# A change to a kernel

A Trainium2 kernel in raw Bass. Each change is traced through the code before it is run; then its result is given, and at the end why.

## The inputs

From the reference program:

~~~python
kernel_name = 'mk_seq_preln_d1_jaxref_r8_b6d8a0'
~~~

The reference program's inputs, by name, type and shape:

~~~text
L0_attn_x: float32 [16, 512, 128]
L0_attn_wq: float32 [128, 128]
L0_attn_wk: float32 [128, 128]
L0_attn_wv: float32 [128, 128]
L0_attn_wo: float32 [128, 128]
L0_ffn_wqkv: float32 [2, 128, 1536]
L0_ffn_q_scale: float32 [2, 64]
L0_ffn_k_scale: float32 [2, 64]
L0_ffn_wo: float32 [2, 512, 128]
L0_ffn_ln_g: float32 [2, 128]
L0_ffn_ln_b: float32 [2, 128]
L0_ffn_w1: float32 [2, 128, 682]
L0_ffn_b1: float32 [2, 682]
L0_ffn_w2: float32 [2, 341, 128]
L0_ffn_b2: float32 [2, 128]
~~~

## The kernel

This version passes the check below. Parts that the changes do not touch are left out, as marked.

~~~python
from contextlib import ExitStack
import numpy as np
import concourse.bass as bass
from concourse import mybir
ALU = mybir.AluOpType
ACT = mybir.ActivationFunctionType
AX = mybir.AxisListType
F32 = mybir.dt.float32
BF16 = mybir.dt.bfloat16
P = 128
B, S, D = 16, 512, 128
NT = S // P
LANES = 2
PAIRS = B // LANES
EPS = 1e-5
H1, E1 = 16, 8
VW = E1 + 1
SPLIT = 3
QK_ROWS = SPLIT * SPLIT * E1
ROWS = QK_ROWS + SPLIT
SEG = {0: (0, 512), 1: (512, 384), 2: (1024, 256), 3: (896, 128)}
SCORES = 1280
SCALE1 = float(1.0 / np.sqrt(E1))
L = 2
H2, E2, WIN = 8, 64, 64
INNER = H2 * E2
PAIR2 = H2 // 2
KEYS = WIN + P
UNITS = NT * PAIR2
HID = int(D * 4 * 2 / 3)
CH = [(0, 128), (128, 128), (256, HID - 256)]
NEG = -3.0e38
DVE_ORDER = 174
class Next:
    def __init__(self, i):
        self.i = i
    def __mul__(self, n):
        return self.i * n + n
class Signal:
    def __init__(self, nc, ctx, name, n=1, uses=1):
        self.sem = [ctx.enter_context(nc.semaphore(f"{name}_{z}")) for z in range(LANES)]
        self.n, self.uses = n, uses
    def at(self, i, k=1, use=0):
        return i * (self.uses * self.n) + use * self.n + k
class Landed:
    def __init__(self, nc, ctx, name, n=1):
        self.sem = ctx.enter_context(nc.semaphore(name))
        self.n = n
    def before(self, i):
        return i * (16 * self.n)
    def now(self, i):
        return i * (16 * self.n) + 16 * self.n
class Chain:
    def __init__(self, nc, ctx, name, per_pair):
        self.sem = ctx.enter_context(nc.semaphore(name))
        self.per_pair, self.count = per_pair, 0
    def mark(self, ins):
        ins.then_inc(self.sem, 1)
        self.count += 1
        return self.count
    def wait(self, eng, i, mark):
        eng.wait_ge(self.sem, i * self.per_pair + mark)
    def link(self, eng, i, ins):
        self.wait(eng, i, self.mark(ins))
def build(nc, t, out):
    with ExitStack() as ctx:
        def sb(name, shape, dt=F32):
            return ctx.enter_context(nc.sbuf_tensor(name, shape, dt))
        def signal(name, n=1, uses=1):
            return Signal(nc, ctx, name, n, uses)
        def landed(name, n=1):
            return [Landed(nc, ctx, f"{name}{z}", n) for z in range(LANES)]
        ident = sb("ident", [P, P])
        identb = sb("identb", [P, P], BF16)
        causal = sb("causal", [P, P], BF16)
        causal_t = sb("causal_t", [P, P], BF16)
# ... lines 77 to 93 left out
        X = [sb(f"X{z}", [P, NT, D]) for z in range(LANES)]
        Z = [sb(f"Z{z}", [P, NT, D]) for z in range(LANES)]
        XN = [sb(f"XN{z}", [P, NT, D]) for z in range(LANES)]
        ZT = [sb(f"ZT{z}", [P, S]) for z in range(LANES)]
# ... lines 98 to 105 left out
        nmax = [sb(f"nmax{z}", [P, NT, H1]) for z in range(LANES)]
        nres = [sb(f"nres{z}", [P, NT, H1]) for z in range(LANES)]
        nparts = [sb(f"nparts{z}", [P, NT, P], BF16) for z in range(LANES)]
# ... lines 109 to 113 left out
        U = [m[:, 0:512] for m in mix]
        MG = [m[:, 512:1024].rearrange("p (t c) -> p t c", t=NT) for m in mix]
        NMT = [m[:, 1024:1280].bitcast(BF16) for m in mix]
        QT = [sb(f"QT{z}", [P, 2, PAIR2, P]) for z in range(LANES)]
        VPB = [sb(f"VPB{z}", [P, 3, PAIR2, P]) for z in range(LANES)]
# ... lines 119 to 125 left out
        QA = [a[:, 0:4096].bitcast(BF16).rearrange("p (h s) -> p h s", h=H1) for a in arr]
        KA = [a[:, 4096:8192].bitcast(BF16).rearrange("p (h s) -> p h s", h=H1) for a in arr]
        SQ = [a[:, 0:1024].rearrange("p (w c) -> p w c", w=2) for a in arr]
        RC = [a[:, 1024:2048].rearrange("p (w c) -> p w c", w=2) for a in arr]
        RS = [a[:, 2048:3072].rearrange("p (w c) -> p w c", w=2) for a in arr]
        QR = [a[:, 3072:4096].rearrange("p (w c) -> p w c", w=2) for a in arr]
        PR = [a[:, 4096:4864].rearrange("p (b h c) -> p b h c", b=2, h=2) for a in arr]
        PM = [a[:, 6144:6656].rearrange("p (b c) -> p b c", b=2) for a in arr]
        PP = [a[:, 6656:6912].rearrange("p (b c) -> p b c", b=2) for a in arr]
        PT = [a[:, 4864:5632].rearrange("p (b c) -> p b c", b=2) for a in arr]
        OT = [a[:, 5632:6144].rearrange("p (j q) -> p j q", j=PAIR2) for a in arr]
# ... lines 137 to 139 left out
        PT1 = [p[:, :].rearrange("p (b c) -> p b c", b=4) for p in prob]
        KT = [p[:, 0:PAIR2 * (WIN + S)].rearrange("p (j s) -> p j s", j=PAIR2) for p in prob]
        V2 = [p[:, 2304:3328].rearrange("p (b c) -> p b c", b=2) for p in prob]
        XT = [p[:, 4608:5120] for p in prob]
        G = [p[:, 2048:2048 + 3 * S].rearrange("p (c s) -> p c s", c=3) for p in prob]
        XN_next = [p[:, 3584:4096].rearrange("p (t d) -> p t d", t=NT) for p in prob]
        XT_next = [p[:, 4096:4608] for p in prob]
        ps = ctx.enter_context(nc.psum_tensor("ps", [P, 8, 512], F32))
        bank = [[ps[:, 4 * z + n, :] for n in range(4)] for z in range(LANES)]
        region = [ps[:, 4 * z:4 * z + 3, :].rearrange("p b c -> p (b c)") for z in range(LANES)]
        parts_dram = [nc.dram_tensor(f"parts{z}", (2, SPLIT * E1, H1 * S), BF16, kind="Internal").ap()
                      for z in range(LANES)]
        consts = ctx.enter_context(nc.semaphore("consts"))
        made = ctx.enter_context(nc.semaphore("made"))
        tables = ctx.enter_context(nc.semaphore("tables"))
# ... lines 155 to 168 left out
        v1_ready = signal("v1_ready")
# ... lines 170 to 174 left out
        parts = signal("parts", n=2)
        stored = [landed("stored_q"), landed("stored_k")]
        laid = landed("laid", 2 * SPLIT + 1)
        scored = signal("scored", n=H1)
        maxed = signal("maxed", n=H1)
        nm_parts = signal("nm_parts")
        nm_tr = signal("nm_tr")
        nmt_ready = signal("nmt_ready")
        nm_laid = landed("nm_laid", SPLIT)
        scored_t = signal("scored_t", n=H1)
        exped = signal("exped", n=H1)
        pv_done = signal("pv_done", n=H1 // 2)
# ... lines 187 to 229 left out
        N_CONST = 17
        N_MADE = 5 * LANES + 1
        block = ctx.enter_context(nc.Block())
        @block.sync
        def _(sp):
# ... lines 235 to 247 left out
            for l in range(L):
                for c, (c0, w) in enumerate(CH):
                    sp.dma_start(w2[0:w, l, c, :], t["w2"][l, c0:c0 + w, :]).then_inc(consts, 16)
                sp.dma_start(rot[:, l, :, :, :], t["rot"]).then_inc(consts, 16)
                for n in range(4):
                    sp.dma_start(scl[:, l, n, :],
                                 t["scl"][l:l + 1, n, :].to_broadcast([P, E2])).then_inc(consts, 16)
            def load_next(batches):
                for z in range(LANES):
                    sp.dma_start(X_next[z], t["x"][batches[z]].rearrange("(t p) d -> p t d", p=P)).then_inc(
                        x_next_in[z].sem, 16)
            def lay_out(n):
                for z in range(LANES):
                    for w in range(2):
                        sp.wait_ge(parts.sem[z], parts.at(n, w + 1))
                        sp.dma_start(parts_dram[z][w].rearrange("(a p) (h s) -> (p h) a s", a=SPLIT, h=H1),
                                     qkp[z][:, w, :, :]).then_inc(stored[w][z].sem, 16)
                for z in range(LANES):
                    for w in range(2):
                        sp.wait_ge(stored[w][z].sem, stored[w][z].now(n))
                        for a in range(SPLIT):
                            r0 = a * SPLIT * E1
# ... lines 270 to 273 left out
                            else:
                                src = parts_dram[z][1]
                                dst = KA[z][r0:r0 + SPLIT * E1, :, :]
                            sp.dma_start(dst, src).then_inc(laid[z].sem, 16)
                    sp.dma_start(KA[z][QK_ROWS:ROWS, :, :], t["ones"]).then_inc(laid[z].sem, 16)
            load_next(list(range(LANES)))
            lay_out(0)
            with sp.Fori(0, PAIRS) as i:
                row = [sp.snap(i * LANES + z) for z in range(2 * LANES)]
                for z in range(LANES):
                    sp.dma_start(X[z][:, :, :],
                                 t["x"][row[z]].rearrange("(t p) d -> p t d", p=P)).then_inc(x_in[z].sem, 16)
                for z in range(LANES):
                    sp.wait_ge(nmt_ready.sem[z], nmt_ready.at(i, 1))
                    for a in range(SPLIT):
                        sp.dma_start(QA[z][QK_ROWS + a:QK_ROWS + a + 1, :, :],
                                     NMT[z][a * H1:(a + 1) * H1, :]).then_inc(nm_laid[z].sem, 16)
                for z in range(LANES):
                    sp.wait_ge(x1_ready.sem[z], x1_ready.at(i, 1))
                load_next(row[LANES:])
                lay_out(Next(i))
                for z in range(LANES):
                    batch = row[z]
                    sp.wait_ge(fin.sem[z], fin.at(i, 1))
                    sp.dma_start(out[batch].rearrange("(t p) d -> p t d", p=P),
                                 XN[z][:, :, :]).then_inc(y_out[z].sem, 16)
            for z in range(LANES):
                sp.wait_ge(y_out[z].sem, 1 + 16 * PAIRS)
                sp.wait_ge(laid[z].sem, laid[z].now(PAIRS))
        @block.tensor
        def _(pe):
            pe.wait_ge(consts, 16 * (N_CONST + L * 8))
            pe.wait_ge(made, N_MADE)
            def turn(dst, src, n=NT):
                for tt in range(n):
                    last = pe.transpose(dst[:, tt * P:(tt + 1) * P], src(tt), ident[:, :])
                return last
            def next_turn(n):
                for z in range(LANES):
                    pe.wait_ge(next_ln.sem[z], next_ln.at(n, 1))
                    turn(bank[z][0], lambda tt: XN_next[z][:, tt, :]).then_inc(next_tr.sem[z], 1)
            def next_project(n, w):
                for z in range(LANES):
                    if w:
                        pe.wait_ge(roped.sem[z], roped.at(n, 1))
                    else:
                        pe.wait_ge(next_xt.sem[z], next_xt.at(n, 1))
                    for m in range(2):
                        mm = pe.matmul(bank[z][m], w1st[:, 2 * w + m, :], XT_next[z], start=True, stop=True)
                    mm.then_inc(proj.sem[z], 1)
            def next_values(n):
                for z in range(LANES):
                    pe.wait_ge(roped.sem[z], roped.at(n, 2))
                    for tt in range(NT):
                        mm = pe.matmul(bank[z][0][:, tt * P:(tt + 1) * P], XT_next[z][:, tt * P:(tt + 1) * P],
                                       w1st[:, 4, :], start=True, stop=True)
                    mm.then_inc(v1_done.sem[z], 1)
            next_turn(0)
            next_project(0, 0)
            next_project(0, 1)
            next_values(0)
            with pe.Fori(0, PAIRS) as i:
                for h in range(H1):
                    for z in range(LANES):
                        if h == 0:
                            pe.wait_ge(v1_ready.sem[z], v1_ready.at(i, 1))
                            pe.wait_ge(laid[z].sem, laid[z].now(i))
                        else:
                            pe.wait_ge(maxed.sem[z], maxed.at(i, h))
                        for r in range(NT):
                            qt = NT - 1 - r
                            c0, w = SEG[r]
                            pe.matmul(region[z][:, c0:c0 + w], QA[z][0:QK_ROWS, h, qt * P:(qt + 1) * P],
                                      KA[z][0:QK_ROWS, h, 0:w], start=True, stop=False)
                            last = pe.matmul(region[z][:, c0 + w - P:c0 + w], identb[:, :], causal[:, :],
                                             start=False, stop=True)
                        last.then_inc(scored.sem[z], 1)
                for z in range(LANES):
                    pe.wait_ge(nm_parts.sem[z], nm_parts.at(i, 1))
                    tp = bank[z][3][:, 0:256].bitcast(BF16)
                    for tt in range(NT):
                        last = pe.transpose(tp[:, tt * P:(tt + 1) * P],
                                            nparts[z][:, tt, :], identb[:, :])
                    last.then_inc(nm_tr.sem[z], 1)
                def values(j):
                    for z in range(LANES):
                        if j == 0:
                            pe.wait_ge(nmt_ready.sem[z], nmt_ready.at(i, 1))
                        elif j % 2 == 0:
                            pe.wait_ge(mg_ready.sem[z], mg_ready.at(i, j // 2))
                        pe.wait_ge(exped.sem[z], exped.at(i, 2 * j + 2))
                    for kt in range(NT):
                        c0, w = SEG[kt]
                        for z in range(LANES):
                            for s in range(2):
                                h = 2 * j + s
                                q0 = 32 * ((h + 2 * z) % 4)
                                last = pe.matmul(bank[z][3][q0:q0 + 32, kt * P:S],
                                                 V1[z][:, kt, h * VW:h * VW + 32],
                                                 PT1[z][:, h % 4, c0:c0 + w], start=(kt == 0), stop=(kt == NT - 1))
                            if kt == NT - 1:
                                last.then_inc(pv_done.sem[z], 1)
                def heads_out(g):
                    for z in range(LANES):
                        pe.wait_ge(u_ready.sem[z], u_ready.at(i, g + 1))
                        turn(bank[z][3], lambda tt: U[z][:, tt * P:(tt + 1) * P]).then_inc(u_tr.sem[z], 1)
                for h in range(H1):
                    for z in range(LANES):
                        if h == 0:
                            pe.wait_ge(maxed.sem[z], maxed.at(i, H1))
                            pe.wait_ge(nm_laid[z].sem, nm_laid[z].now(i))
                        else:
                            pe.wait_ge(exped.sem[z], exped.at(i, h))
                        for kt in range(NT):
                            c0, w = SEG[kt]
                            pe.matmul(region[z][:, c0:c0 + w], KA[z][0:ROWS, h, kt * P:(kt + 1) * P],
                                      QA[z][0:ROWS, h, kt * P:S], start=True, stop=False)
                            last = pe.matmul(region[z][:, c0:c0 + P], identb[:, :], causal_t[:, :],
                                             start=False, stop=True)
                        last.then_inc(scored_t.sem[z], 1)
                    if h % 2 == 0 and h >= 2:
                        values(h // 2 - 1)
                    if h % 4 == 1 and h >= 5:
                        heads_out(h // 4 - 1)
                values(H1 // 2 - 1)
                heads_out(3)
                for z in range(LANES):
                    pe.wait_ge(mg_ready.sem[z], mg_ready.at(i, 4))
                    pe.wait_ge(exped.sem[z], exped.at(i, H1))
                    turn(bank[z][0], lambda tt: MG[z][:, tt, :]).then_inc(tr_done.sem[z], 1)
                for z in range(LANES):
                    pe.wait_ge(xt_ready.sem[z], xt_ready.at(i, 1, 0))
                    for tt in range(NT):
                        last = pe.matmul(bank[z][1][:, tt * P:(tt + 1) * P], XT[z][:, tt * P:(tt + 1) * P],
                                         w1st[:, 5, :], start=True, stop=True)
                    last.then_inc(wo_done.sem[z], 1)
                def project_qk(l, tt):
                    for z in range(LANES):
                        if tt == 0:
                            pe.wait_ge(zt_ready.sem[z], zt_ready.at(i, 1, l))
                        else:
                            pe.wait_ge(kt_ready.sem[z], kt_ready.at(i, tt, l))
                            pe.wait_ge(qt_ready.sem[z], qt_ready.at(i, tt, l))
                        for n in range(2):
                            mm = pe.matmul(bank[z][n], ZT[z][:, tt * P:(tt + 1) * P],
                                           wqkv[:, l, n * INNER:(n + 1) * INNER], start=True, stop=True)
                        mm.then_inc(qk_done.sem[z], 1)
                def project_v(l, tt):
                    for z in range(LANES):
                        pe.wait_ge(q_rot.sem[z], q_rot.at(i, tt + 1, l))
                        pe.wait_ge(squared.sem[z], squared.at(i, tt + 1, l))
                        pe.matmul(bank[z][0], ZT[z][:, tt * P:(tt + 1) * P], wqkv[:, l, 2 * INNER:3 * INNER],
                                  start=True, stop=True).then_inc(v_done.sem[z], 1)
                def turn_q(l, tt):
                    for z in range(LANES):
                        pe.wait_ge(q_ready.sem[z], q_ready.at(i, tt + 1, l))
                        pe.wait_ge(rot_done.sem[z], rot_done.at(i, tt + 1, l))
                        if tt >= 2:
                            pe.wait_ge(z_acc.sem[z], z_acc.at(i, tt - 1, l))
                        turn(bank[z][1], lambda j: QR[z][:, 0, j * P:(j + 1) * P]).then_inc(q_tr.sem[z], 1)
                def turn_k(l, tt):
                    for z in range(LANES):
                        pe.wait_ge(k_ready.sem[z], k_ready.at(i, tt + 1, l))
                        pe.wait_ge(v2_ready.sem[z], v2_ready.at(i, tt + 1, l))
                        turn(bank[z][0], lambda j: QR[z][:, 1, j * P:(j + 1) * P]).then_inc(k_tr.sem[z], 1)
                def scores(l, u):
                    tt, j = u // PAIR2, u % PAIR2
# ... lines 441 to 483 left out
                def merge(l, tt):
                    for z in range(LANES):
                        pe.wait_ge(ot_ready.sem[z], ot_ready.at(i, PAIR2 * (tt + 1), l))
                        if tt + 2 < NT:
                            pe.wait_ge(rot_done.sem[z], rot_done.at(i, tt + 3, l))
                        for j in range(PAIR2):
                            mm = pe.matmul(bank[z][1][:, 0:D], OT[z][:, j, :], wo2[:, l, j, :],
                                           start=(j == 0), stop=(j == PAIR2 - 1))
                        mm.then_inc(wo2_done.sem[z], 1)
# ... lines 493 to 568 left out
        def _(v):
# ... lines 570 to 598 left out
            def normalise(n, z, dst, pieces, which, use=0):
                (_, mv, _, rstd), _, root, done = which
                v.wait_ge(root.sem[z], root.at(n, 1, use))
                for tt in range(NT):
                    c = 0
                    for piece in pieces(z, tt):
                        w = piece.shape[-1]
                        ins = v.tensor_scalar(dst[z][:, tt, c:c + w], piece, mv[z][:, tt, 0:1],
                                              rstd[z][:, tt:tt + 1], ALU.subtract, ALU.mult)
                        c += w
                ins.then_inc(done.sem[z], 1)
            next_x = lambda z, tt: [X_next[z][:, tt, :]]
            def next_moments(n, i):
                for z in range(LANES):
                    v.wait_ge(x_next_in[z].sem, x_next_in[z].now(n))
                moments(i, next_x, following)
            def next_normalise(n):
                for z in range(LANES):
                    normalise(n, z, XN_next, next_x, following)
            def next_rope(n, w):
                for z in range(LANES):
                    v.wait_ge(proj.sem[z], proj.at(n, w + 1))
                    v.tensor_tensor(rope_t[z][:, w, :], bank[z][0], cos1[:, :], ALU.mult)
                    v.tensor_tensor(rope_s[z][:, w, :], bank[z][1], sin1[:, :],
                                    ALU.mult).then_inc(roped.sem[z], 1)
            def next_sum(n, w):
                for z in range(LANES):
                    v.wait_ge(roped.sem[z], roped.at(n, w + 1))
                    v.tensor_tensor(rope_t[z][:, w, :], rope_t[z][:, w, :], rope_s[z][:, w, :],
                                    ALU.add).then_inc(rope_sum.sem[z], 1)
            def next_rest(n, w):
                for z in range(LANES):
                    v.wait_ge(part_hi.sem[z], part_hi.at(n, w + 1))
                    v.tensor_tensor(rope_s[z][:, w, :], rope_t[z][:, w, :], qkp[z][:, w, 0, :],
                                    ALU.subtract).then_inc(part_res.sem[z], 1)
            def next_low(n, w):
                for z in range(LANES):
                    v.wait_ge(part_mid.sem[z], part_mid.at(n, w + 1))
                    v.tensor_tensor(qkp[z][:, w, 2, :], rope_s[z][:, w, :], qkp[z][:, w, 1, :],
                                    ALU.subtract).then_inc(parts.sem[z], 1)
            next_moments(0, 0)
            next_normalise(0)
            for step in (next_rope, next_sum, next_rest, next_low):
                for w in range(2):
                    step(0, w)
            before_loop = chain.count
            with v.Fori(0, PAIRS) as i:
                for h in range(H1):
                    for z in range(LANES):
                        v.wait_ge(scored.sem[z], scored.at(i, h + 1))
                        for r in range(NT):
                            c0, w = SEG[r]
                            ins = v.tensor_reduce(nmax[z][:, NT - 1 - r, h:h + 1], region[z][:, c0:c0 + w], AX.X,
                                                  ALU.max, negate=True)
                        ins.then_inc(maxed.sem[z], 1)
                for z in range(LANES):
                    v.wait_ge(maxed.sem[z], maxed.at(i, H1))
                    chain.link(v, i, v.tensor_copy(nparts[z][:, :, 0:H1], nmax[z][:, :, :]))
                    chain.link(v, i, v.tensor_tensor(nres[z][:, :, :], nmax[z][:, :, :], nparts[z][:, :, 0:H1],
                                                     ALU.subtract))
                    chain.link(v, i, v.tensor_copy(nparts[z][:, :, 1 * H1:2 * H1], nres[z][:, :, :]))
                    v.tensor_tensor(nparts[z][:, :, 2 * H1:3 * H1], nres[z][:, :, :], nparts[z][:, :, 1 * H1:2 * H1],
                                    ALU.subtract).then_inc(nm_parts.sem[z], 1)
                for g in range(4):
                    for z in range(LANES):
                        v.wait_ge(u_tr.sem[z], u_tr.at(i, g + 1))
                        heads = bank[z][3].rearrange("p (t c e) -> p t c e", t=NT, c=4)
                        chain.link(v, i, v.reciprocal(rec1[z][:, :, :], heads[:, :, :, E1]))
                        for half in range(2):
                            c = (2 * half + 2 * z) % 4
                            dst = MG[z][:, :, (4 * g + 2 * half) * E1:(4 * g + 2 * half + 2) * E1]
                            ins = v.tensor_tensor(dst.rearrange("p t (c e) -> p t c e", c=2),
                                                  heads[:, :, c:c + 2, 0:E1],
                                                  rec1[z][:, :, c:c + 2].unsqueeze(3).to_broadcast([P, NT, 2, E1]),
                                                  ALU.mult)
                        ins.then_inc(mg_ready.sem[z], 1)
                for z in range(LANES):
                    v.wait_ge(x_in[z].sem, x_in[z].now(i))
                    v.wait_ge(wo_done.sem[z], wo_done.at(i, 1))
                    v.tensor_tensor(X[z][:, :, :].rearrange("p t d -> p (t d)"), bank[z][1],
# ... lines 679 to 684 left out
                def rotate(l, tt, w):
                    for z in range(LANES):
# ... lines 687 to 696 left out
                        for s in range(2):
                            o, n = 32 * s, 32 * (1 - s)
                            ins = v.tensor_tensor(
                                ds[:, :, o:o + 32], src[:, :, n:n + 32],
                                rot[:, l, 2 * w + 1, tt:tt + 1, o:o + 32].to_broadcast([P, H2, 32]), ALU.mult)
                        ins.then_inc((rot_done if w else q_rot).sem[z], 1)
                def norms(l, tt):
                    for z in range(LANES):
                        v.wait_ge(squared.sem[z], squared.at(i, tt + 1, l))
                        if tt:
                            v.wait_ge(inv_ready.sem[z], inv_ready.at(i, tt, l))
                        chain.link(v, i, v.tensor_reduce(
                            ss[z][:, :], SQ[z][:, :, :].rearrange("p w (h e) -> p (w h) e", e=E2), AX.X, ALU.add))
                        v.tensor_scalar(ss[z][:, :], ss[z][:, :], 1e-24, None, ALU.max).then_inc(ss_ready.sem[z], 1)
                def q_over(l, tt):
                    for z in range(LANES):
                        v.wait_ge(q_tr.sem[z], q_tr.at(i, tt + 1, l))
                        if tt:
                            v.wait_ge(s2_done.sem[z], s2_done.at(i, tt * PAIR2, l))
                        for s in range(2):
                            ins = v.tensor_copy(QT[z][s * E2:(s + 1) * E2, s, :, :],
                                                bank[z][1][s * E2:(s + 1) * E2, :].rearrange("p (j q) -> p j q", j=PAIR2))
                        ins.then_inc(qt_ready.sem[z], 1)
                def maxima(l, u):
                    tt, j, b = u // PAIR2, u % PAIR2, 2 * (u % 2)
                    for z in range(LANES):
                        v.wait_ge(s2_done.sem[z], s2_done.at(i, u + 1, l))
                        if j == 0:
                            v.wait_ge(inv_ready.sem[z], inv_ready.at(i, tt + 1, l))
                        chain.link(v, i, v.tensor_reduce(
                            nm2[z][:, b:b + 2], bank[z][2][:, 0:2 * KEYS].rearrange("p (h c) -> p h c", h=2),
                            AX.X, ALU.max, negate=True))
                        v.tensor_tensor(nb2[z][:, b:b + 2], nm2[z][:, b:b + 2], inv[z][:, tt % 2, 2 * j:2 * j + 2],
                                        ALU.mult).then_inc(nb2_ready.sem[z], 1)
# ... lines 731 to 745 left out
                def add_heads(l, tt):
                    for z in range(LANES):
                        v.wait_ge(wo2_done.sem[z], wo2_done.at(i, tt + 1, l))
                        v.tensor_tensor(Z[z][:, tt, :], bank[z][1][:, 0:D], Z[z][:, tt, :],
                                        ALU.add).then_inc(z_acc.sem[z], 1)
# ... lines 751 to 819 left out
        def _(a):
            a.wait_ge(consts, 16 * (N_CONST + L * 8))
            a.wait_ge(made, N_MADE)
            def next_x_over(n):
                for z in range(LANES):
                    a.wait_ge(next_tr.sem[z], next_tr.at(n, 1))
                    a.copy(XT_next[z], bank[z][0]).then_inc(next_xt.sem[z], 1)
            def next_high(n, w):
                for z in range(LANES):
                    a.wait_ge(rope_sum.sem[z], rope_sum.at(n, w + 1))
                    a.copy(qkp[z][:, w, 0, :], rope_t[z][:, w, :]).then_inc(part_hi.sem[z], 1)
            def next_middle(n, w):
                for z in range(LANES):
                    a.wait_ge(part_res.sem[z], part_res.at(n, w + 1))
                    a.copy(qkp[z][:, w, 1, :], rope_s[z][:, w, :]).then_inc(part_mid.sem[z], 1)
            def next_v_over(n):
                for z in range(LANES):
                    a.wait_ge(v1_done.sem[z], v1_done.at(n, 1))
                    a.copy(V1[z][:, :, 0:H1 * VW].rearrange("p t (h e) -> p t h e", h=H1)[:, :, :, 0:E1],
                           bank[z][0].rearrange("p (t h e) -> p t h e", t=NT, h=H1)).then_inc(v1_ready.sem[z], 1)
            next_x_over(0)
            next_high(0, 0)
            next_high(0, 1)
            next_middle(0, 0)
            next_middle(0, 1)
            next_v_over(0)
            with a.Fori(0, PAIRS) as i:
                for z in range(LANES):
                    a.wait_ge(nm_tr.sem[z], nm_tr.at(i, 1))
                    a.copy(NMT[z], bank[z][3][:, 0:256].bitcast(BF16)).then_inc(nmt_ready.sem[z], 1)
                def evacuate(g):
                    for z in range(LANES):
                        a.wait_ge(pv_done.sem[z], pv_done.at(i, 2 * g + 2))
                        a.copy(U[z], bank[z][3]).then_inc(u_ready.sem[z], 1)
                for h in range(H1):
                    for z in range(LANES):
                        a.wait_ge(scored_t.sem[z], scored_t.at(i, h + 1))
                        if h >= 4:
                            a.wait_ge(pv_done.sem[z], pv_done.at(i, (h - 4) // 2 + 1))
                        a.activation(PT1[z][:, h % 4, :], region[z][:, 0:SCORES], ACT.Exp,
                                     scale=SCALE1).then_inc(exped.sem[z], 1)
                    if h % 4 == 0 and h >= 4:
                        evacuate(h // 4 - 1)
                evacuate(3)
                for z in range(LANES):
                    a.wait_ge(tr_done.sem[z], tr_done.at(i, 1, 0))
                    a.copy(XT[z], bank[z][0]).then_inc(xt_ready.sem[z], 1)
                def squares(l, tt):
                    for z in range(LANES):
                        a.wait_ge(qk_done.sem[z], qk_done.at(i, tt + 1, l))
                        if tt:
                            a.wait_ge(ss_ready.sem[z], ss_ready.at(i, tt, l))
                        a.activation(SQ[z][:, 1, :], bank[z][1], ACT.Square).then_inc(k_squared.sem[z], 1)
                        a.wait_ge(q_rot.sem[z], q_rot.at(i, tt + 1, l))
                        a.activation(SQ[z][:, 0, :], bank[z][0], ACT.Square).then_inc(squared.sem[z], 1)
                def v_over(l, tt):
                    for z in range(LANES):
                        a.wait_ge(v_done.sem[z], v_done.at(i, tt + 1, l))
                        if tt > 1:
                            a.wait_ge(pv2.sem[z], pv2.at(i, (tt - 1) * PAIR2, l))
                        a.copy(V2[z][:, tt % 2, :], bank[z][0])
                        last64 = bank[z][0][64:128, :].rearrange("p (j s e) -> p j s e", j=PAIR2, s=2)
                        a.copy(VPB[z][64:128, tt % 3, :, 64:128], last64[:, :, 1, :])
                        a.copy(VPB[z][0:64, tt % 3, :, 0:64], last64[:, :, 0, :]).then_inc(v2_ready.sem[z], 1)
                def k_over(l, tt):
                    for z in range(LANES):
                        a.wait_ge(k_tr.sem[z], k_tr.at(i, tt + 1, l))
                        a.copy(KT[z][:, :, WIN + tt * P:WIN + (tt + 1) * P],
                               bank[z][0].rearrange("p (j q) -> p j q", j=PAIR2)).then_inc(kt_ready.sem[z], 1)
                def exps(l, u):
                    tt, j, b = u // PAIR2, u % PAIR2, 2 * (u % 2)
                    for z in range(LANES):
                        a.wait_ge(nb2_ready.sem[z], nb2_ready.at(i, u + 1, l))
                        if u >= 2:
                            a.wait_ge(p_ready.sem[z], p_ready.at(i, u - 1, l))
                        for s in range(2):
                            ins = a.activation(PR[z][:, u % 2, s, :], bank[z][2][:, s * KEYS:(s + 1) * KEYS], ACT.Exp,
                                               bias=nb2[z][:, b + s:b + s + 1],
                                               scale=inv[z][:, tt % 2, 2 * j + s:2 * j + s + 1],
                                               accum_out=sum2[z][:, b + s:b + s + 1])
                        ins.then_inc(exp2.sem[z], 1)
                def p_over(l, u):
                    w = (3 if u >= PAIR2 else 2) * P
                    for z in range(LANES):
                        a.wait_ge(p_tr.sem[z], p_tr.at(i, u + 1, l))
                        if u:
                            a.wait_ge(pv2.sem[z], pv2.at(i, u, l))
                        a.copy(PT[z][:, u % 2, 0:w], bank[z][3][:, 0:w]).then_inc(pt_ready.sem[z], 1)
                def o_over(l, u):
                    for z in range(LANES):
                        a.wait_ge(pv2.sem[z], pv2.at(i, u + 1, l))
                        if u >= PAIR2:
                            a.wait_ge(wo2_done.sem[z], wo2_done.at(i, u // PAIR2, l))
                        a.copy(OT[z][:, u % PAIR2, :], bank[z][3][:, 3 * P:4 * P]).then_inc(ot_ready.sem[z], 1)
# ... lines 914 to 970 left out
            def next_root(n):
                for z in range(LANES):
                    g.wait_ge(next_var.sem[z], next_var.at(n, 1))
                    g.tensor_tensor(rstd_next[z][:, :], veps_next[z][:, :], nhalf[:, 0:NT],
                                    ALU.pow).then_inc(next_rstd.sem[z], 1)
            next_root(0)
            with g.Fori(0, PAIRS) as i:
                def root(z, use):
                    g.wait_ge(ln_var.sem[z], ln_var.at(i, 1, use))
                    g.tensor_tensor(rstd[z][:, :], veps[z][:, :], nhalf[:, 0:NT], ALU.pow).then_inc(ln_rstd.sem[z], 1)
# ... lines 981 to 1042 left out
def kernel(**inputs):
# ... lines 1044 to 1047 left out
    def by_width(w, order):
        return w.reshape(H1, E1, D)[:, order].transpose(2, 1, 0).reshape(D, D)
# ... lines 1050 to 1052 left out
    for c, (c0, w) in enumerate(CH):
# ... lines 1054 to 1066 left out
    t = {n[3:]: nc.dram_tensor(n, v.shape, mybir.dt.from_np(v.dtype), kind="ExternalInput").ap()
         for n, v in arrays.items()}
    out = nc.dram_tensor("out", (B, S, D), F32, kind="ExternalOutput").ap()
# ... lines 1070 to 1072 left out
~~~

## The check

Each version is built for the chip and then run in the instruction-level simulator with its race detector on. The run must end, and the outputs must be finite and agree with the reference within bounds. A version can fail by a data race, a semaphore race, a deadlock, NaN or inf, wrong values, a read of memory that it has not written, or a refusal by the build. The simulator fills memory that was never written with NaN and refuses most reads of bytes that still belong to an earlier tile. The race detector takes semaphore waits and drains, with what follows from them, as order. Queue order serves between TensorE's matmuls and transposes, except in the row-tile case below; on another engine it does not order a compute instruction's write after an earlier compute instruction's read, whatever the distance. It also counts as data races, when nothing orders them, two engines on one PSUM bank and 32-partition quadrant, reads included; two matmuls from different row tiles of one tiling mode into one bank and quadrant; and two Pool instructions in which different Q7 cores both read or both write the same 16 partitions, the cores being counted from each operand's start partition. A wait on an engine's compute instruction covers its earlier compute instructions. Most reads of SBUF or PSUM bytes last written under another tensor's name are refused, padding included.

## Change 1, to the kernel above

~~~diff
--- before.py
+++ after.py
@@ -19,6 +19,10 @@
 QK_ROWS = SPLIT * SPLIT * E1
 ROWS = QK_ROWS + SPLIT
 SEG = {0: (0, 512), 1: (512, 384), 2: (1024, 256), 3: (896, 128)}
+CHUNKS = ((0,), (1, 3), (2,))
+GROUP = 4
+GROUPS = H1 // GROUP
+LAG = 5
 SCORES = 1280
 SCALE1 = float(1.0 / np.sqrt(E1))
 L = 2
@@ -30,7 +34,7 @@
 HID = int(D * 4 * 2 / 3)
 CH = [(0, 128), (128, 128), (256, HID - 256)]
 NEG = -3.0e38
-DVE_ORDER = 174
+DVE_ORDER = 192
 class Next:
     def __init__(self, i):
         self.i = i
@@ -48,6 +52,8 @@
         self.n = n
     def before(self, i):
         return i * (16 * self.n)
+    def at(self, i, k):
+        return i * (16 * self.n) + 16 * k
     def now(self, i):
         return i * (16 * self.n) + 16 * self.n
 class Chain:
@@ -146,7 +152,7 @@
         XT_next = [p[:, 4096:4608] for p in prob]
         ps = ctx.enter_context(nc.psum_tensor("ps", [P, 8, 512], F32))
         bank = [[ps[:, 4 * z + n, :] for n in range(4)] for z in range(LANES)]
-        region = [ps[:, 4 * z:4 * z + 3, :].rearrange("p b c -> p (b c)") for z in range(LANES)]
+        for_max, for_exp = [ps[:, b:b + 3, :].rearrange("p b c -> p (b c)") for b in (0, 4)]
         parts_dram = [nc.dram_tensor(f"parts{z}", (2, SPLIT * E1, H1 * S), BF16, kind="Internal").ap()
                       for z in range(LANES)]
         consts = ctx.enter_context(nc.semaphore("consts"))
@@ -175,12 +181,12 @@
         parts = signal("parts", n=2)
         stored = [landed("stored_q"), landed("stored_k")]
         laid = landed("laid", 2 * SPLIT + 1)
-        scored = signal("scored", n=H1)
-        maxed = signal("maxed", n=H1)
-        nm_parts = signal("nm_parts")
-        nm_tr = signal("nm_tr")
-        nmt_ready = signal("nmt_ready")
-        nm_laid = landed("nm_laid", SPLIT)
+        scored = signal("scored", n=3 * H1)
+        maxed = signal("maxed", n=3 * H1)
+        nm_parts = signal("nm_parts", n=GROUPS)
+        nm_tr = signal("nm_tr", n=GROUPS)
+        nmt_ready = signal("nmt_ready", n=GROUPS)
+        nm_laid = landed("nm_laid", GROUPS * SPLIT)
         scored_t = signal("scored_t", n=H1)
         exped = signal("exped", n=H1)
         pv_done = signal("pv_done", n=H1 // 2)
@@ -283,11 +289,13 @@
                 for z in range(LANES):
                     sp.dma_start(X[z][:, :, :],
                                  t["x"][row[z]].rearrange("(t p) d -> p t d", p=P)).then_inc(x_in[z].sem, 16)
-                for z in range(LANES):
-                    sp.wait_ge(nmt_ready.sem[z], nmt_ready.at(i, 1))
-                    for a in range(SPLIT):
-                        sp.dma_start(QA[z][QK_ROWS + a:QK_ROWS + a + 1, :, :],
-                                     NMT[z][a * H1:(a + 1) * H1, :]).then_inc(nm_laid[z].sem, 16)
+                for g in range(GROUPS):
+                    for z in range(LANES):
+                        sp.wait_ge(nmt_ready.sem[z], nmt_ready.at(i, g + 1))
+                        for a in range(SPLIT):
+                            h0 = g * GROUP
+                            sp.dma_start(QA[z][QK_ROWS + a:QK_ROWS + a + 1, h0:h0 + GROUP, :],
+                                         NMT[z][a * H1 + h0:a * H1 + h0 + GROUP, :]).then_inc(nm_laid[z].sem, 16)
                 for z in range(LANES):
                     sp.wait_ge(x1_ready.sem[z], x1_ready.at(i, 1))
                 load_next(row[LANES:])
@@ -333,33 +341,49 @@
             next_project(0, 1)
             next_values(0)
             with pe.Fori(0, PAIRS) as i:
-                for h in range(H1):
-                    for z in range(LANES):
-                        if h == 0:
-                            pe.wait_ge(v1_ready.sem[z], v1_ready.at(i, 1))
-                            pe.wait_ge(laid[z].sem, laid[z].now(i))
-                        else:
-                            pe.wait_ge(maxed.sem[z], maxed.at(i, h))
-                        for r in range(NT):
+                def scores_max(h, z):
+                    if h == 0:
+                        pe.wait_ge(v1_ready.sem[z], v1_ready.at(i, 1))
+                        pe.wait_ge(laid[z].sem, laid[z].now(i))
+                    for c, ranks in enumerate(CHUNKS):
+                        if z or h:
+                            pe.wait_ge(maxed.sem[1 - z], maxed.at(i, 3 * (h if z else h - 1) + c + 1))
+                        if z == 0 and h > GROUP and h % GROUP == 1 and c == 2:
+                            for o in range(LANES):
+                                pe.wait_ge(nmt_ready.sem[o], nmt_ready.at(i, h // GROUP))
+                        for r in ranks:
                             qt = NT - 1 - r
                             c0, w = SEG[r]
-                            pe.matmul(region[z][:, c0:c0 + w], QA[z][0:QK_ROWS, h, qt * P:(qt + 1) * P],
+                            pe.matmul(for_max[:, c0:c0 + w], QA[z][0:QK_ROWS, h, qt * P:(qt + 1) * P],
                                       KA[z][0:QK_ROWS, h, 0:w], start=True, stop=False)
-                            last = pe.matmul(region[z][:, c0 + w - P:c0 + w], identb[:, :], causal[:, :],
+                            last = pe.matmul(for_max[:, c0 + w - P:c0 + w], identb[:, :], causal[:, :],
                                              start=False, stop=True)
                         last.then_inc(scored.sem[z], 1)
-                for z in range(LANES):
-                    pe.wait_ge(nm_parts.sem[z], nm_parts.at(i, 1))
-                    tp = bank[z][3][:, 0:256].bitcast(BF16)
-                    for tt in range(NT):
-                        last = pe.transpose(tp[:, tt * P:(tt + 1) * P],
-                                            nparts[z][:, tt, :], identb[:, :])
-                    last.then_inc(nm_tr.sem[z], 1)
+                def turn_maxima(g):
+                    for z in range(LANES):
+                        if z == 0:
+                            for o in range(LANES):
+                                pe.wait_ge(maxed.sem[o], maxed.at(i, 3 * min(g * GROUP + GROUP + 1, H1)))
+                        pe.wait_ge(nm_parts.sem[z], nm_parts.at(i, g + 1))
+                        tp = bank[0][2][:, z * 256:(z + 1) * 256].bitcast(BF16)
+                        for tt in range(NT):
+                            last = pe.transpose(tp[:, tt * P:(tt + 1) * P], nparts[z][:, tt, :], identb[:, :])
+                        last.then_inc(nm_tr.sem[z], 1)
+                def scores_exp(h, z):
+                    if h % GROUP == 0:
+                        pe.wait_ge(nm_laid[z].sem, nm_laid[z].at(i, SPLIT * (h // GROUP + 1)))
+                    if z or h:
+                        pe.wait_ge(exped.sem[1 - z], exped.at(i, h + z))
+                    for kt in range(NT):
+                        c0, w = SEG[kt]
+                        pe.matmul(for_exp[:, c0:c0 + w], KA[z][0:ROWS, h, kt * P:(kt + 1) * P],
+                                  QA[z][0:ROWS, h, kt * P:S], start=True, stop=False)
+                        last = pe.matmul(for_exp[:, c0:c0 + P], identb[:, :], causal_t[:, :],
+                                         start=False, stop=True)
+                    last.then_inc(scored_t.sem[z], 1)
                 def values(j):
                     for z in range(LANES):
-                        if j == 0:
-                            pe.wait_ge(nmt_ready.sem[z], nmt_ready.at(i, 1))
-                        elif j % 2 == 0:
+                        if j and j % 2 == 0:
                             pe.wait_ge(mg_ready.sem[z], mg_ready.at(i, j // 2))
                         pe.wait_ge(exped.sem[z], exped.at(i, 2 * j + 2))
                     for kt in range(NT):
@@ -377,29 +401,24 @@
                     for z in range(LANES):
                         pe.wait_ge(u_ready.sem[z], u_ready.at(i, g + 1))
                         turn(bank[z][3], lambda tt: U[z][:, tt * P:(tt + 1) * P]).then_inc(u_tr.sem[z], 1)
-                for h in range(H1):
-                    for z in range(LANES):
-                        if h == 0:
-                            pe.wait_ge(maxed.sem[z], maxed.at(i, H1))
-                            pe.wait_ge(nm_laid[z].sem, nm_laid[z].now(i))
-                        else:
-                            pe.wait_ge(exped.sem[z], exped.at(i, h))
-                        for kt in range(NT):
-                            c0, w = SEG[kt]
-                            pe.matmul(region[z][:, c0:c0 + w], KA[z][0:ROWS, h, kt * P:(kt + 1) * P],
-                                      QA[z][0:ROWS, h, kt * P:S], start=True, stop=False)
-                            last = pe.matmul(region[z][:, c0:c0 + P], identb[:, :], causal_t[:, :],
-                                             start=False, stop=True)
-                        last.then_inc(scored_t.sem[z], 1)
+                for t in range(H1 + LAG):
+                    h = t - LAG
+                    for z in range(LANES):
+                        if t < H1:
+                            scores_max(t, z)
+                        if h >= 0:
+                            scores_exp(h, z)
                     if h % 2 == 0 and h >= 2:
                         values(h // 2 - 1)
                     if h % 4 == 1 and h >= 5:
                         heads_out(h // 4 - 1)
+                    if t % GROUP == 0 and 0 < t <= H1:
+                        turn_maxima(t // GROUP - 1)
                 values(H1 // 2 - 1)
                 heads_out(3)
                 for z in range(LANES):
                     pe.wait_ge(mg_ready.sem[z], mg_ready.at(i, 4))
-                    pe.wait_ge(exped.sem[z], exped.at(i, H1))
+                    pe.wait_ge(exped.sem[1], exped.at(i, H1))
                     turn(bank[z][0], lambda tt: MG[z][:, tt, :]).then_inc(tr_done.sem[z], 1)
                 for z in range(LANES):
                     pe.wait_ge(xt_ready.sem[z], xt_ready.at(i, 1, 0))
@@ -643,23 +662,29 @@
                     step(0, w)
             before_loop = chain.count
             with v.Fori(0, PAIRS) as i:
-                for h in range(H1):
-                    for z in range(LANES):
-                        v.wait_ge(scored.sem[z], scored.at(i, h + 1))
-                        for r in range(NT):
-                            c0, w = SEG[r]
-                            ins = v.tensor_reduce(nmax[z][:, NT - 1 - r, h:h + 1], region[z][:, c0:c0 + w], AX.X,
-                                                  ALU.max, negate=True)
-                        ins.then_inc(maxed.sem[z], 1)
-                for z in range(LANES):
-                    v.wait_ge(maxed.sem[z], maxed.at(i, H1))
-                    chain.link(v, i, v.tensor_copy(nparts[z][:, :, 0:H1], nmax[z][:, :, :]))
-                    chain.link(v, i, v.tensor_tensor(nres[z][:, :, :], nmax[z][:, :, :], nparts[z][:, :, 0:H1],
-                                                     ALU.subtract))
-                    chain.link(v, i, v.tensor_copy(nparts[z][:, :, 1 * H1:2 * H1], nres[z][:, :, :]))
-                    v.tensor_tensor(nparts[z][:, :, 2 * H1:3 * H1], nres[z][:, :, :], nparts[z][:, :, 1 * H1:2 * H1],
-                                    ALU.subtract).then_inc(nm_parts.sem[z], 1)
-                for g in range(4):
+                def row_maxima(h):
+                    for z in range(LANES):
+                        for c, ranks in enumerate(CHUNKS):
+                            v.wait_ge(scored.sem[z], scored.at(i, 3 * h + c + 1))
+                            for r in ranks:
+                                c0, w = SEG[r]
+                                ins = v.tensor_reduce(nmax[z][:, NT - 1 - r, h:h + 1], for_max[:, c0:c0 + w], AX.X,
+                                                      ALU.max, negate=True)
+                            ins.then_inc(maxed.sem[z], 1)
+                def maxima_parts(g):
+                    hs = slice(g * GROUP, (g + 1) * GROUP)
+                    part = lambda z, a: nparts[z][:, :, a * H1 + g * GROUP:a * H1 + (g + 1) * GROUP]
+                    for z in range(LANES):
+                        v.wait_ge(maxed.sem[z], maxed.at(i, 3 * (g + 1) * GROUP))
+                        if g:
+                            v.wait_ge(nm_tr.sem[z], nm_tr.at(i, g))
+                        chain.link(v, i, v.tensor_copy(part(z, 0), nmax[z][:, :, hs]))
+                        chain.link(v, i, v.tensor_tensor(nres[z][:, :, hs], nmax[z][:, :, hs], part(z, 0),
+                                                         ALU.subtract))
+                        chain.link(v, i, v.tensor_copy(part(z, 1), nres[z][:, :, hs]))
+                        v.tensor_tensor(part(z, 2), nres[z][:, :, hs], part(z, 1),
+                                        ALU.subtract).then_inc(nm_parts.sem[z], 1)
+                def heads_over_sum(g):
                     for z in range(LANES):
                         v.wait_ge(u_tr.sem[z], u_tr.at(i, g + 1))
                         heads = bank[z][3].rearrange("p (t c e) -> p t c e", t=NT, c=4)
@@ -672,6 +697,15 @@
                                                   rec1[z][:, :, c:c + 2].unsqueeze(3).to_broadcast([P, NT, 2, E1]),
                                                   ALU.mult)
                         ins.then_inc(mg_ready.sem[z], 1)
+                for t in range(H1 + LAG):
+                    if t < H1:
+                        row_maxima(t)
+                        if t % GROUP == GROUP - 1:
+                            maxima_parts(t // GROUP)
+                    h = t - LAG
+                    if h % 4 == 1 and h >= 5:
+                        heads_over_sum(h // 4 - 1)
+                heads_over_sum(3)
                 for z in range(LANES):
                     v.wait_ge(x_in[z].sem, x_in[z].now(i))
                     v.wait_ge(wo_done.sem[z], wo_done.at(i, 1))
@@ -844,22 +878,28 @@
             next_middle(0, 1)
             next_v_over(0)
             with a.Fori(0, PAIRS) as i:
-                for z in range(LANES):
-                    a.wait_ge(nm_tr.sem[z], nm_tr.at(i, 1))
-                    a.copy(NMT[z], bank[z][3][:, 0:256].bitcast(BF16)).then_inc(nmt_ready.sem[z], 1)
+                def maxima_over(g):
+                    for z in range(LANES):
+                        a.wait_ge(nm_tr.sem[1], nm_tr.at(i, g + 1))
+                        if g:
+                            a.wait_ge(nm_laid[z].sem, nm_laid[z].at(i, SPLIT * g))
+                        a.copy(NMT[z], bank[0][2][:, z * 256:(z + 1) * 256].bitcast(BF16)).then_inc(nmt_ready.sem[z], 1)
                 def evacuate(g):
                     for z in range(LANES):
                         a.wait_ge(pv_done.sem[z], pv_done.at(i, 2 * g + 2))
                         a.copy(U[z], bank[z][3]).then_inc(u_ready.sem[z], 1)
-                for h in range(H1):
-                    for z in range(LANES):
+                for t in range(H1 + LAG):
+                    h = t - LAG
+                    for z in range(LANES if h >= 0 else 0):
                         a.wait_ge(scored_t.sem[z], scored_t.at(i, h + 1))
                         if h >= 4:
                             a.wait_ge(pv_done.sem[z], pv_done.at(i, (h - 4) // 2 + 1))
-                        a.activation(PT1[z][:, h % 4, :], region[z][:, 0:SCORES], ACT.Exp,
+                        a.activation(PT1[z][:, h % 4, :], for_exp[:, 0:SCORES], ACT.Exp,
                                      scale=SCALE1).then_inc(exped.sem[z], 1)
                     if h % 4 == 0 and h >= 4:
                         evacuate(h // 4 - 1)
+                    if t % GROUP == 0 and 0 < t <= H1:
+                        maxima_over(t // GROUP - 1)
                 evacuate(3)
                 for z in range(LANES):
                     a.wait_ge(tr_done.sem[z], tr_done.at(i, 1, 0))
~~~

### Trace

1. Hunks in order.
- Constants: `CHUNKS`, `GROUP = 4`, `GROUPS = 4`, `LAG = 5`; `DVE_ORDER` 174 to 192.
- `Landed.at` is added.
- `region` per lane becomes `for_max` (PSUM banks 0-2) and `for_exp` (banks 4-6), each shared by both lanes.
- `scored` and `maxed` count 48 per pair; `nm_parts`, `nm_tr`, `nmt_ready` count 4; `nm_laid` counts 12 DMAs.
- SP copies NMT into QA rows 72-74, four heads at a time.
- PE: `scores_max`, `turn_maxima` (bank 2), `scores_exp`, interleaved over 21 trips; `values(0)` loses its `nmt_ready` wait; the MG turn waits on `exped.sem[1]`.
- DVE: `row_maxima`, `maxima_parts`, `heads_over_sum`, interleaved.
- ACT: `maxima_over` per group, exps lagging by 5.

2. Do the chunks match banks? SEG 0 is columns 0-511, bank 0. SEG 1 and 3 are 512-895 and 896-1023, bank 1. SEG 2 is 1024-1279, bank 2. In bank 1, r=1 finishes its causal add before r=3 issues `start=True`, so the cleared written-bits harm no open group. The Trainium skill's PSUM page limits the damage of a clear to groups still open.

3. Can PE write a `for_max` bank that DVE still reads? The wait is `maxed.at(i, 3 * (h if z else h - 1) + c + 1)` on lane 1-z. For h=0, z=1, c=0 it is maxed[0] >= 1, lane 0's bank 0 reduction. For h=7, z=0, c=1 it is maxed[1] >= 20, head 6 lane 1 chunk 1. For h=15, z=1, c=2 it is maxed[0] >= 48. DVE goes lane 0, lane 1, chunks 0-2, and increments after both reductions of chunk (1,3). Every previous reader is covered. In the other direction, DVE waits `scored.at(i, 3 * h + c + 1)`, the exact chunk.

4. First trip, h=0, z=0, has no `maxed` wait. Lane 0's banks 0-2 were last used by the preceding layers and by `next_v_over`. For pair 0, `v1_ready.sem[0]` covers ACT's earlier reads, and `next_values` waited on `roped` for DVE; in later pairs PE's `hid` waits at the end of the preceding layer cover the last reads of both engines. Banks 4-6 are first written by `scores_exp(0, 0)` at t=5, after PE waited `v1_ready.sem[1]` in `scores_max(0, 1)`. Lane 0 writing lane 1's banks is covered too, in later pairs by PE's `hid` wait for lane 1.

5. Does `turn_maxima` collide in bank 2? At t=4, g=0, PE has issued heads 0-4 and waits both `maxed` at 15, heads 0-4 complete. At t=16, g=3, `min(17, 16)` gives 48. Lanes take fp32 columns 0-255 and 256-511, each viewed as 512 bf16, in aligned pairs. ACT waits `nm_tr.sem[1]`, the later lane, before either copy, so PE is no longer writing bank 2. PE's next bank-2 write, head 5, 9 or 13, c=2, lane 0, waits both `nmt_ready` at 1, 2, 3. After g=3 the next bank-2 writes come in the layers, and PE has since waited on later ACT exps (`exped` 16).

6. Does the shared `for_exp` stay ordered? Lane 0 head h waits exped[1] >= h; lane 1 waits exped[0] >= h+1. ACT alternates lanes in that order. At the end, bank 4 for the MG turn needs exped[1] >= 16, ACT's last exp; bank 0 was freed by maxed 48. Closed.

7. The nparts chain. `maxima_parts(g)` waits its own `maxed` at 12(g+1), then links copy, subtract and copy; the final subtract raises `nm_parts`. For g>0 it waits `nm_tr` >= g, so PE finished reading nparts before columns change. For g=0 of the next pair, DVE has passed `scored` waits from PE instructions after the last turn. Links: formerly 2*3 = 6, now 4*2*3 = 24, a rise of 18; 174+18 = 192.

8. The first turn reads all 128 columns of nparts, while only columns 0-3, 16-19 and 32-35 are filled by DVE in pair 0. Who wrote columns 4-15? The initial fill of nparts is in left-out lines. The earlier turn also read columns 48-127, which no printed DVE line writes, so some unseen fill exists; its extent is not shown. Rows from unfilled columns are never taken by the SP DMA of that group, and later groups overwrite them before their use. This stays the residual uncertainty.

9. NMT and its DMAs. `maxima_over(g)` rewrites all of NMT, waiting `nm_laid` at 3g DMAs, that is 16*3g: group g-1 has fully landed, so no read is overtaken. Can increments of another group meet PE's wait 16*3(g+1)? Group g+1's DMAs follow its `nmt_ready`, which follows ACT's wait for 3(g+1) DMAs; no mixing. Across pairs, PE waits 12 DMAs at h=12, and ACT is behind it through `scored_t`. Shapes: source partitions a*16+4g to +4 by 512, destination `[1, 4, 512]`, 2048 elements each. QA rows 72-74 lie outside `QA[z][0:QK_ROWS]`, and `scores_exp` reads only heads whose group has landed.

10. Deadlock? t=4: DVE runs heads 0-3, parts 0, head 4; PE turns; ACT at t=4 copies. t=5: PE head 5 passes; SP lands group 0; exp of head 0 proceeds. t=8: PE issues head 8 and exp scores 3, then turn 1; DVE's parts 1 needs nm_tr 1, from t=4; ACT finishes exp 3, then copies. t=9: `values(1)` needs exped 4, and ACT's `evacuate(0)` needs pv_done 2 from it. t=10: `heads_out(0)` precedes DVE's `heads_over_sum(0)`, which follows `row_maxima(10)`, already issued by PE. t=11: `scores_max(11, 1)` needs DVE past that sum, whose turn is issued. `values(2)` needs mg_ready 1, available. t=16: turn 3 needs maxed 48 and parts 3, done at DVE t=15. t=18: sum 2 serves `values(6)`. t=20: head 15; then `values(7)`, `evacuate(3)`, `heads_out(3)`, sum 3. No cycle appears.

11. `values(0)` without `nmt_ready`: bank 3 no longer holds the transposed maxima, so the removed order guarded nothing still present. Its PT1 operand comes with exped 2. PT1 slot reuse still waits pv_done: h=4 waits 1, h=15 waits 6, `values(5)`, which read heads 10-11. `rec1` reuse goes through mg_ready, `values`, then u_tr.

12. Names: `for t in range(H1 + LAG)` makes `t` local to the PE, DVE and ACT functions. The printed uses of the `t[...]` dictionary stand in SP's function; none is printed in these three, though parts are left out. `h` is negative for t<5, but each modulo test also needs h >= 2, 4 or 5. `region` has no printed remaining use.

13. Weighing: no printed line leaves a conflict, a miscounted wait or a cycle. The riskiest access is the transpose of both lanes into bank 2 between score chunks; it is closed by `maxed.at(i, 3 * min(g * GROUP + GROUP + 1, H1))` before it and the `nmt_ready` wait at c == 2 after it. The unseen fill of nparts is the main doubt. The forecast is a pass.

Verdict before the run: it passes the check (chance of passing: 86 in 100).

### Result

The version passed the check.

## Why change 1 passed

A near version failed with a data race:

~~~text
PsumBankConflict: PSUM bank conflict (core 0): Activation READ(ps) and the earlier PE WRITE(ps) both use PSUM bank 2, partitions 0-31, and nothing orders them: the earlier instruction is PE instruction #112 and engine Activation is only synchronized with PE instructions through #108.
Prior Instruction I-439 :  PE Matmult out=[dt.bfloat16@ps_set+2944:[[8192, 128], [1, 128]]] in=[dt.bfloat16@identb_set:[[128, 128], [1, 128]], dt.bfloat16@nparts1_set+384:[[512, 128], [1, 128]]] start_tensor_calc=True stop_tensor_calc=True is_transpose=True tile_size=(128, 128) tile_position=(0, 0)  update:S[nm_tr_1]++1
[cut]
~~~

From that version to this one:

~~~diff
--- before.py
+++ after.py
@@ -413,5 +413,5 @@
                     if h % 4 == 1 and h >= 5:
                         heads_out(h // 4 - 1)
-                    if t % GROUP == 0 and t:
+                    if t % GROUP == 0 and 0 < t <= H1:
                         turn_maxima(t // GROUP - 1)
                 values(H1 // 2 - 1)
@@ -881,5 +881,5 @@
                 def maxima_over(g):
                     for z in range(LANES):
-                        a.wait_ge(nm_tr.sem[z], nm_tr.at(i, g + 1))
+                        a.wait_ge(nm_tr.sem[1], nm_tr.at(i, g + 1))
                         if g:
                             a.wait_ge(nm_laid[z].sem, nm_laid[z].at(i, SPLIT * g))
@@ -899,5 +899,5 @@
                     if h % 4 == 0 and h >= 4:
                         evacuate(h // 4 - 1)
-                    if t % GROUP == 0 and t:
+                    if t % GROUP == 0 and 0 < t <= H1:
                         maxima_over(t // GROUP - 1)
                 evacuate(3)
~~~

The weak spot is PSUM bank 2, which now serves head scores and both lanes' transposed maxima. Lane 0 takes fp32 columns 0-255 and lane 1 takes 256-511, so the bytes are disjoint but the bank is shared. ACT must not copy lane 0's half while PE still writes lane 1's. `a.wait_ge(nm_tr.sem[1], nm_tr.at(i, g + 1))` prevents that: PE turns lane 0 first, then lane 1, and a wait on its last transpose covers the earlier ones.

The near version waited on `nm_tr.sem[z]`. Its message fits exactly. The write at bf16 offset 2944 is 2048 + 512 + 384, lane 1's fourth transpose, PE #112, which raises `nm_tr_1`. ACT was synchronised only through #108, four transposes earlier, so lane 0's last one. The reader is likely the copy into `NMT[0]`; the message cuts it off.

The deciding rule, that two engines on one bank and quadrant need ordering whatever the columns, is in the message and in the Trainium skill's PSUM page. The other edges hold too: PE waits `maxed` of both lanes before the turn, and `nmt_ready` of both lanes before heads 5, 9 and 13 reuse bank 2.

On a chip. No chip run of this version is shown, and a pass in the simulator leaves that open.

The trace in hindsight. The forecast was right. Step 5 decided it: it saw that ACT "waits `nm_tr.sem[1]`, the later lane, before either copy", which is the line the near version lacked. Step 13 chose the same access as riskiest, though it named only the `maxed` and `nmt_ready` edges there. Recounted: `maxed` thresholds 1, 20 and 48, the `DVE_ORDER` rise 24 - 6 = 18, `pv_done` 6 for head 15, and bank-2 reuse at heads 5, 9, 13. Step 8 rested on the unseen initial fill of `nparts`, and step 12 on unseen uses of `t` and `region`; the pass settles both doubts for the simulator.

To carry over. When two lanes' results are packed into one PSUM bank and quadrant, check that the reading engine waits for the last writer of that bank and quadrant, not only for the writer of its own columns, or that the later writer waits for the reader.
